# First hand-synchronised version: GroupNorm, three interleaved GRU and conv line scans with fp16 hi/lo products, 1x1 combine and residual

A Trainium2 kernel in raw Bass, reviewed for correctness before it was run.

## The reference

~~~python
import numpy as np
import jax
import jax.numpy as jnp
def _softmax(x, axis=-1):
    return jax.nn.softmax(x, axis=axis)
def _gelu(x):
    return jax.nn.gelu(x, approximate=True)
def _silu(x):
    return jax.nn.silu(x)
def _sigmoid(x):
    return jax.nn.sigmoid(x)
def _layernorm(x, axis=-1, eps=1e-05):
    m = jnp.mean(x, axis=axis, keepdims=True)
    v = jnp.var(x, axis=axis, keepdims=True)
    return (x - m) / jnp.sqrt(v + eps)
def _scatter_add(tgt, idx, src, axis=0):
    return tgt.at[idx].add(src)
def _segment_sum(src, seg, n):
    return jax.ops.segment_sum(src, seg, n)
kernel_name = 'mk_conv_preact_d1_conv_nchw256_r2_446599'
def setup_inputs(seed: int=0):
    np.random.seed(seed)
    _w = jnp.asarray
    def _rec_inputs():
        import jax
        import jax.numpy as jnp
        _gk = jax.random.key(seed)
        x = 7.22e-05 + 1 * jax.random.normal(jax.random.fold_in(_gk, 1), (8, 128, 32, 32), jnp.float32)
        return x
    x = _rec_inputs()
    def _L0_conv_setup():
        import jax, jax.numpy as jnp
        import numpy as np
        from jax import lax
        B, C, H, W = (8, 128, 32, 32)
        def _conv1d(x, w, b):
            y = lax.conv_general_dilated(x, w, (1,), ((1, 1),), dimension_numbers=('NCH', 'OIH', 'NCH'))
            return y + b[None, :, None]
        def _gru_step(x, h, wih, whh):
            gi = x @ wih.T
            gh = h @ whh.T
            ir, iz, i_n = jnp.split(gi, 3, axis=-1)
            hr, hz, h_n = jnp.split(gh, 3, axis=-1)
            r = jax.nn.sigmoid(ir + hr)
            z = jax.nn.sigmoid(iz + hz)
            n = jnp.tanh(i_n + r * h_n)
            return (1.0 - z) * n + z * h
        def _direction(xs, wih, whh, cw, cb):
            T, b, c, L = xs.shape
            def step(h, xr):
                xi = xr.transpose(0, 2, 1).reshape(b * L, c)
                out = _gru_step(xi, h, wih, whh)
                ctx = out.reshape(b, L, c).transpose(0, 2, 1)
                h_new = jnp.tanh(_conv1d(ctx, cw, cb)).transpose(0, 2, 1).reshape(b * L, c)
                return (h_new, ctx)
            h0 = jnp.zeros((b * L, c), xs.dtype)
            _, ctxs = lax.scan(step, h0, xs)
            return ctxs
        key = jax.random.key(seed)
        ks = jax.random.split(key, 20)
        s = 1.0 / np.sqrt(C)
        d = {'x': jax.random.normal(ks[0], (B, C, H, W), jnp.float32)}
        names = ['d', 'u', 'l', 'r']
        for i, nm in enumerate(names):
            d[f'wih_{nm}'] = jax.random.normal(ks[1 + 4 * i], (3 * C, C), jnp.float32) * s
            d[f'whh_{nm}'] = jax.random.normal(ks[2 + 4 * i], (3 * C, C), jnp.float32) * s
            d[f'cw_{nm}'] = jax.random.normal(ks[3 + 4 * i], (C, C, 3), jnp.float32) * s
            d[f'cb_{nm}'] = jnp.zeros((C,), jnp.float32)
        d['w_comb'] = jax.random.normal(ks[17], (C, 4 * C), jnp.float32) * (1.0 / np.sqrt(4 * C))
        d['b_comb'] = jnp.zeros((C,), jnp.float32)
        return d
    _L0_conv_all = _L0_conv_setup()
    _L0_conv_in = {k: v for k, v in _L0_conv_all.items() if k in ('wih_d', 'whh_d', 'cw_d', 'cb_d', 'wih_u', 'whh_u', 'cw_u', 'cb_u', 'wih_l', 'whh_l', 'cw_l', 'cb_l', 'wih_r', 'whh_r', 'cw_r', 'cb_r', 'w_comb', 'b_comb')}
    del _L0_conv_all
    return {'x': x, 'L0_conv_wih_d': _L0_conv_in['wih_d'], 'L0_conv_whh_d': _L0_conv_in['whh_d'], 'L0_conv_cw_d': _L0_conv_in['cw_d'], 'L0_conv_cb_d': _L0_conv_in['cb_d'], 'L0_conv_wih_u': _L0_conv_in['wih_u'], 'L0_conv_whh_u': _L0_conv_in['whh_u'], 'L0_conv_cw_u': _L0_conv_in['cw_u'], 'L0_conv_cb_u': _L0_conv_in['cb_u'], 'L0_conv_wih_l': _L0_conv_in['wih_l'], 'L0_conv_whh_l': _L0_conv_in['whh_l'], 'L0_conv_cw_l': _L0_conv_in['cw_l'], 'L0_conv_cb_l': _L0_conv_in['cb_l'], 'L0_conv_wih_r': _L0_conv_in['wih_r'], 'L0_conv_whh_r': _L0_conv_in['whh_r'], 'L0_conv_cw_r': _L0_conv_in['cw_r'], 'L0_conv_cb_r': _L0_conv_in['cb_r'], 'L0_conv_w_comb': _L0_conv_in['w_comb'], 'L0_conv_b_comb': _L0_conv_in['b_comb']}
def reference(x, L0_conv_wih_d, L0_conv_whh_d, L0_conv_cw_d, L0_conv_cb_d, L0_conv_wih_u, L0_conv_whh_u, L0_conv_cw_u, L0_conv_cb_u, L0_conv_wih_l, L0_conv_whh_l, L0_conv_cw_l, L0_conv_cb_l, L0_conv_wih_r, L0_conv_whh_r, L0_conv_cw_r, L0_conv_cb_r, L0_conv_w_comb, L0_conv_b_comb):
    import jax
    import jax.numpy as jnp
    def _L0_conv_ref(x, wih_d, whh_d, cw_d, cb_d, wih_u, whh_u, cw_u, cb_u, wih_l, whh_l, cw_l, cb_l, wih_r, whh_r, cw_r, cb_r, w_comb, b_comb):
        import jax, jax.numpy as jnp
        import numpy as np
        from jax import lax
        B, C, H, W = (8, 128, 32, 32)
        def _conv1d(x, w, b):
            y = lax.conv_general_dilated(x, w, (1,), ((1, 1),), dimension_numbers=('NCH', 'OIH', 'NCH'))
            return y + b[None, :, None]
        def _gru_step(x, h, wih, whh):
            gi = x @ wih.T
            gh = h @ whh.T
            ir, iz, i_n = jnp.split(gi, 3, axis=-1)
            hr, hz, h_n = jnp.split(gh, 3, axis=-1)
            r = jax.nn.sigmoid(ir + hr)
            z = jax.nn.sigmoid(iz + hz)
            n = jnp.tanh(i_n + r * h_n)
            return (1.0 - z) * n + z * h
        def _direction(xs, wih, whh, cw, cb):
            T, b, c, L = xs.shape
            def step(h, xr):
                xi = xr.transpose(0, 2, 1).reshape(b * L, c)
                out = _gru_step(xi, h, wih, whh)
                ctx = out.reshape(b, L, c).transpose(0, 2, 1)
                h_new = jnp.tanh(_conv1d(ctx, cw, cb)).transpose(0, 2, 1).reshape(b * L, c)
                return (h_new, ctx)
            h0 = jnp.zeros((b * L, c), xs.dtype)
            _, ctxs = lax.scan(step, h0, xs)
            return ctxs
        b, c, h, w = x.shape
        xs_h = x.transpose(2, 0, 1, 3)
        ctx_above = _direction(xs_h, wih_d, whh_d, cw_d, cb_d).transpose(1, 2, 0, 3)
        ctx_below = _direction(xs_h[::-1], wih_u, whh_u, cw_u, cb_u)[::-1].transpose(1, 2, 0, 3)
        xs_w = x.transpose(3, 0, 1, 2)
        _unused_left = _direction(xs_w, wih_l, whh_l, cw_l, cb_l)
        ctx_left = _direction(xs_w[::-1], wih_r, whh_r, cw_r, cb_r)[::-1].transpose(1, 2, 3, 0)
        ctx_right = jnp.zeros_like(ctx_left)
        context_map = jnp.concatenate([ctx_above, ctx_below, ctx_left, ctx_right], axis=1)
        out = jnp.einsum('bchw,oc->bohw', context_map, w_comb) + b_comb[None, :, None, None]
        return out
    def _gn(v, G=32, eps=1e-05):
        B_, C_, H_, W_ = v.shape
        g = v.reshape(B_, G, C_ // G, H_, W_)
        m = jnp.mean(g, axis=(2, 3, 4), keepdims=True)
        s = jnp.var(g, axis=(2, 3, 4), keepdims=True)
        return ((g - m) / jnp.sqrt(s + eps)).reshape(v.shape)
    def _ln_c(v, eps=1e-06):
        m = jnp.mean(v, axis=1, keepdims=True)
        s = jnp.var(v, axis=1, keepdims=True)
        return (v - m) / jnp.sqrt(s + eps)
    def _ln_t(v, eps=1e-05):
        m = jnp.mean(v, axis=-1, keepdims=True)
        s = jnp.var(v, axis=-1, keepdims=True)
        return (v - m) / jnp.sqrt(s + eps)
    def _to_tokens(v):
        B_, C_, H_, W_ = v.shape
        return v.reshape(B_, C_, H_ * W_).transpose(0, 2, 1)
    def _from_tokens(t, like):
        B_, C_, H_, W_ = like.shape
        return t.transpose(0, 2, 1).reshape(B_, C_, H_, W_)
    x = x + _L0_conv_ref(_gn(x), L0_conv_wih_d, L0_conv_whh_d, L0_conv_cw_d, L0_conv_cb_d, L0_conv_wih_u, L0_conv_whh_u, L0_conv_cw_u, L0_conv_cb_u, L0_conv_wih_l, L0_conv_whh_l, L0_conv_cw_l, L0_conv_cb_l, L0_conv_wih_r, L0_conv_whh_r, L0_conv_cw_r, L0_conv_cb_r, L0_conv_w_comb, L0_conv_b_comb)
    return x
_drawn_inputs = setup_inputs
def setup_inputs(seed=0):
    import zlib
    import numpy as np
    out = dict(_drawn_inputs(seed))
    spreads = {'L0_conv_cb_d': (0.0, 0.1),
     'L0_conv_cb_u': (0.0, 0.272),
     'L0_conv_cb_l': (0.0, 0.1),
     'L0_conv_cb_r': (0.0, 0.1),
     'L0_conv_b_comb': (0.0, 0.1)}
    factors = {}
    for name, (base, spread) in spreads.items():
        noise = np.random.default_rng([zlib.crc32(name.encode()), seed]).standard_normal(out[name].shape)
        drawn = base * np.exp(spread * noise) if base else spread * noise
        out[name] = jnp.asarray(drawn.astype(out[name].dtype))
    for name, factor in factors.items():
        out[name] = (out[name] * factor).astype(out[name].dtype)
    return out
~~~

## The kernel

A first version; none has passed the check yet.

The kernel normalises x by group, then runs the three live directional scans (down, up, right-to-left) as one software pipeline, each direction trailing the one before it by one position. Every fp32 operand of the scan and combine products is split into a high and a low fp16 part with power-of-two scales, so that three fast fp16 products stand in for one fp32 product. ACT, DVE and PE each run a peeled first trip, a dynamic loop over steps 1 to 30 and two peeled closing trips, ordered only by per-direction counting semaphores. The unused left scan and the zero context block are dropped, and x is reloaded for the residual add.

~~~python
import concourse.bass as bass
import concourse.mybir as mybir
B, C, H, W = 8, 128, 32, 32
GROUPS = 32
GROUP_C = C // GROUPS
LINE = W
STEPS = H
COLS = B * LINE
PAD = LINE + 2
SPACE = H * W
DIRS = 3
GATES = 3
TAPS = 3
DIR_BLOCKS = 2 * GATES + TAPS
BLOCKS = DIRS * DIR_BLOCKS + DIRS
SETS = 2 * DIRS + 1
EPS = 1e-5
ACT_SCALE = 512.0
W_TOP = 2.0 ** 14
LEAST_MAX = 2.0 ** -100
HI, LO = 0, 1
OUT_COLS = 512
CHUNK_ROWS = OUT_COLS // W
CHUNKS_B = SPACE // OUT_COLS
RING = 4
HALF_B = B // 2
def build(nc, x_d, w_d, bias_d, out_d):
    from contextlib import ExitStack
    f32, f16, i32 = mybir.dt.float32, mybir.dt.float16, mybir.dt.int32
    ALU, ACT, AX = mybir.AluOpType, mybir.ActivationFunctionType, mybir.AxisListType
    with ExitStack() as ctx:
        def sb(name, shape, dt):
            return ctx.enter_context(nc.sbuf_tensor(name, shape, dt))
        def sem(name):
            return ctx.enter_context(nc.semaphore(name))
        def per_dir(name):
            return [sem(f"{name}_{k}") for k in range(DIRS)]
        ctx_store = [sb(f"ctx_store_{k}", [C, 2, STEPS, B, PAD], f16) for k in range(DIRS)]
        x_rows = sb("x_rows", [C, 2, H, B, W], f16)
        x_cols = sb("x_cols", [C, 2, W, B, H], f16)
        w_parts = sb("w_parts", [C, 2, BLOCKS, C], f16)
        rz = [sb(f"rz_{k}", [C, 2, COLS], f32) for k in range(DIRS)]
        npre = [sb(f"npre_{k}", [C, COLS], f32) for k in range(DIRS)]
        nval = [sb(f"nval_{k}", [C, COLS], f32) for k in range(DIRS)]
        hval = [sb(f"hval_{k}", [C, COLS], f32) for k in range(DIRS)]
        blend = [sb(f"blend_{k}", [C, COLS], f32) for k in range(DIRS)]
        h_parts = [sb(f"h_parts_{k}", [C, 2, COLS], f16) for k in range(DIRS)]
        biases = sb("biases", [C, DIRS + 1], f32)
        absmax = sb("absmax", [C, SETS], f32)
        allmax = sb("allmax", [C, SETS], f32)
        pow2 = sb("pow2", [C, SETS], f32)
        w_scale = sb("w_scale", [C, SETS], f32)
        descale = sb("descale", [C, SETS], f32)
        group_avg = sb("group_avg", [C, C], f32)
        stats = sb("stats", [C, B, CHUNKS_B, 6], f32)
        meanvar = sb("meanvar", [C, B, 2], f32)
        gmean = sb("gmean", [C, B], f32)
        dev = sb("dev", [C, B], f32)
        gvar = sb("gvar", [C, B], f32)
        minus_half = sb("minus_half", [C, B], f32)
        inv_std = sb("inv_std", [C, B], f32)
        x_scale = sb("x_scale", [C, B], f32)
        x32 = ctx_store[0][:].rearrange("p a t b l -> p (a t b l)")[:, 0:2 * B * SPACE] \
            .bitcast(f32).rearrange("p (b h w) -> p b h w", b=B, h=H)
        w32 = ctx_store[1][:].rearrange("p a t b l -> p (a t b l)")[:, 0:2 * BLOCKS * C] \
            .bitcast(f32).rearrange("p (n c) -> p n c", n=BLOCKS)
        x_again = x_rows[:].rearrange("p a h b w -> p (a h b w)").bitcast(f32) \
            .rearrange("p (b s) -> p b s", b=B)
        y_sb = x_cols[:].rearrange("p a w b h -> p (a w b h)").bitcast(f32) \
            .rearrange("p (n s) -> p n s", n=B * CHUNKS_B)
        def bank(name):
            return ctx.enter_context(nc.psum_tensor(name, [C, 512], f32))
        rz_bank = [bank(f"rz_bank_{k}") for k in range(DIRS)]
        n_bank = [bank(f"n_bank_{k}") for k in range(DIRS)]
        conv_bank = [bank(f"conv_bank_{i}") for i in range(2)]
        y_bank = [rz_bank[0], n_bank[0], rz_bank[1], n_bank[1]]
        w_loaded = sem("w_loaded")
        bias_loaded = sem("bias_loaded")
        x_loaded = [sem(f"x_loaded_{b}") for b in range(B)]
        x_reloaded = [sem(f"x_reloaded_{b}") for b in range(B)]
        pool_built = sem("pool_built")
        stats_done = sem("stats_done")
        aggr_done = sem("aggr_done")
        mean_avg = sem("mean_avg")
        dve_chain = sem("dve_chain")
        spread_done = sem("spread_done")
        var_avg = sem("var_avg")
        var_eps = sem("var_eps")
        pow_done = sem("pow_done")
        x_normed = sem("x_normed")
        xrow_hi = sem("xrow_hi")
        xcol_hi = sem("xcol_hi")
        xrow_lo = sem("xrow_lo")
        xcol_lo = sem("xcol_lo")
        max_done = sem("max_done")
        allmax_done = sem("allmax_done")
        scale_done = sem("scale_done")
        w_scaled = sem("w_scaled")
        w_hi_done = sem("w_hi_done")
        w_lo_done = sem("w_lo_done")
        pads_zero = sem("pads_zero")
        rz_ready = per_dir("rz_ready")
        n_ready = per_dir("n_ready")
        conv_ready = per_dir("conv_ready")
        sig_done = per_dir("sig_done")
        rh_done = per_dir("rh_done")
        npre_done = per_dir("npre_done")
        n_done = per_dir("n_done")
        diff_done = per_dir("diff_done")
        zdiff_done = per_dir("zdiff_done")
        ctx_done = per_dir("ctx_done")
        ctx_hi_done = per_dir("ctx_hi_done")
        ctx_lo_done = per_dir("ctx_lo_done")
        h_done = per_dir("h_done")
        h_hi_done = per_dir("h_hi_done")
        h_lo_done = per_dir("h_lo_done")
        y_ready = sem("y_ready")
        y_biased = sem("y_biased")
        y_summed = sem("y_summed")
        y_stored = sem("y_stored")
        def line(k, step):
            return step if k == 0 else STEPS - 1 - step
        def lagged(t, j, lag):
            return (j - lag) % DIRS, t + (j - lag) // DIRS
        def exists(step, last=STEPS - 1):
            return not isinstance(step, int) or 0 <= step <= last
        def is_first(step):
            return isinstance(step, int) and step == 0
        def blocks(eng, block):
            for j in range(DIRS):
                block(0, j)
            with eng.Fori(1, STEPS - 1) as t:
                for j in range(DIRS):
                    block(t, j)
            for t in (STEPS - 1, STEPS):
                for j in range(DIRS):
                    block(t, j)
        def w_block(part, k, n):
            return w_parts[:, part, k * DIR_BLOCKS + n, :]
        def gate_scale(k):
            return descale[:, k:k + 1]
        def conv_scale(k):
            return descale[:, DIRS + k:DIRS + k + 1]
        block = ctx.enter_context(nc.Block())
        @block.sync
        def _(sp):
            sp.dma_start(w32, w_d.rearrange("p (n c) -> p n c", n=BLOCKS)).then_inc(w_loaded, 16)
            sp.dma_start(biases[:], bias_d).then_inc(bias_loaded, 16)
            for b in range(B):
                sp.dma_start(x32[:, b, :, :], x_d[b, :, :, :]).then_inc(x_loaded[b], 16)
            sp.wait_ge(n_ready[0], STEPS)
            sp.wait_ge(n_ready[1], STEPS)
            for b in range(B):
                sp.dma_start(x_again[:, b, :], x_d[b, :, :, :].rearrange("c h w -> c (h w)")) \
                    .then_inc(x_reloaded[b], 16)
            for c in range(B * CHUNKS_B):
                b, part = divmod(c, CHUNKS_B)
                sp.wait_ge(y_summed, c + 1)
                sp.dma_start(out_d[b, :, part * CHUNK_ROWS:(part + 1) * CHUNK_ROWS, :]
                             .rearrange("c h w -> c (h w)"), y_sb[:, c, :]) \
                    .then_inc(y_stored, 16)
            sp.wait_ge(y_stored, 16 * B * CHUNKS_B)
        @block.gpsimd
        def _(pool):
            nc.gpsimd.memset(minus_half[:], -0.5)
            nc.gpsimd.memset(group_avg[:], 1.0 / GROUP_C).then_inc(pool_built, 1)
            groups = group_avg[:].rearrange("p (g c) -> p g c", g=GROUPS)
            pool.wait_ge(pool_built, 1)
            nc.gpsimd.affine_select(out=groups, in_=groups, compare_op=ALU.is_ge, fill=0.0, base=0,
                                    pattern=[[-GROUP_C, GROUPS], [0, GROUP_C]],
                                    channel_multiplier=1).then_inc(pool_built, 1)
            pool.wait_ge(pool_built, 2)
            nc.gpsimd.affine_select(out=groups, in_=groups, compare_op=ALU.is_ge, fill=0.0,
                                    base=GROUP_C - 1, pattern=[[GROUP_C, GROUPS], [0, GROUP_C]],
                                    channel_multiplier=-1).then_inc(pool_built, 1)
            ends = ctx_store[2][:, :, :, :, 0:PAD:PAD - 1].rearrange("p a t b e -> p (a t) b e")
            nc.gpsimd.memset(ends, 0.0).then_inc(pads_zero, 1)
            pool.wait_ge(max_done, SETS)
            nc.gpsimd.partition_all_reduce(allmax[:], absmax[:], C, bass.bass_isa.ReduceOp.max) \
                .then_inc(allmax_done, 1)
            done = 0
            for s, (lo, hi) in enumerate(WEIGHT_SETS):
                pool.wait_ge(w_hi_done, s + 1)
                nc.gpsimd.tensor_tensor(out=w_parts[:, LO, lo:hi, :], in0=w32[:, lo:hi, :],
                                        in1=w_parts[:, HI, lo:hi, :], op=ALU.subtract) \
                    .then_inc(w_lo_done, 1)
                if s in (2, 5):
                    half = s // 3
                    pool.wait_ge(var_eps, half + 1)
                    hb = slice(half * HALF_B, (half + 1) * HALF_B)
                    nc.gpsimd.tensor_tensor(out=inv_std[:, hb], in0=gvar[:, hb], in1=minus_half[:, hb],
                                            op=ALU.pow).then_inc(pow_done, 1)
            for b in range(B):
                pool.wait_ge(xrow_lo, b + 1)
                nc.gpsimd.tensor_copy(x_cols[:, LO, :, b, :],
                                      x_rows[:, LO, :, b, :].rearrange("p h w -> p w h")) \
                    .then_inc(xcol_lo, 1)
            pool.wait_ge(w_lo_done, SETS)
            pool.wait_ge(xcol_hi, B)
            for k in (0, 1):
                ends = ctx_store[k][:, :, :, :, 0:PAD:PAD - 1].rearrange("p a t b e -> p (a t) b e")
                nc.gpsimd.memset(ends, 0.0).then_inc(pads_zero, 1)
        @block.scalar
        def _(act):
            act.wait_ge(w_loaded, 16)
            act.wait_ge(scale_done, 1)
            for s, (lo, hi) in enumerate(WEIGHT_SETS):
                nc.scalar.activation(w32[:, lo:hi, :], w32[:, lo:hi, :], ACT.Copy,
                                     scale=w_scale[:, s:s + 1]).then_inc(w_scaled, 1)
            for s, (lo, hi) in enumerate(WEIGHT_SETS):
                act.wait_ge(w_scaled, s + 1)
                nc.scalar.activation(w_parts[:, HI, lo:hi, :], w32[:, lo:hi, :], ACT.Copy) \
                    .then_inc(w_hi_done, 1)
            for b in range(B):
                act.wait_ge(x_normed, b + 1)
                nc.scalar.activation(x_rows[:, HI, :, b, :], x32[:, b, :, :], ACT.Copy) \
                    .then_inc(xrow_hi, 1)
                nc.scalar.activation(x_cols[:, HI, :, b, :],
                                     x32[:, b, :, :].rearrange("p h w -> p w h"), ACT.Copy) \
                    .then_inc(xcol_hi, 1)
            act.wait_ge(bias_loaded, 16)
            act.wait_ge(xrow_lo, B)
            act.wait_ge(pads_zero, DIRS)
            def steps(t, j):
                k, s = lagged(t, j, 2)
                if exists(s, STEPS - 2):
                    act.wait_ge(conv_ready[k], s + 1)
                    nc.scalar.activation(hval[k][:], conv_bank[k % 2][:, 0:COLS], ACT.Tanh,
                                         bias=biases[:, k:k + 1], scale=conv_scale(k)) \
                        .then_inc(h_done[k], 1)
                    act.wait_ge(h_done[k], s + 1)
                    nc.scalar.activation(h_parts[k][:, HI, :], hval[k][:], ACT.Copy, scale=ACT_SCALE) \
                        .then_inc(h_hi_done[k], 1)
                k, s = lagged(t, j, 1)
                if exists(s):
                    act.wait_ge(ctx_done[k], s + 1)
                    nc.scalar.activation(ctx_store[k][:, HI, line(k, s), :, 1:1 + LINE],
                                         blend[k][:].rearrange("p (b l) -> p b l", b=B),
                                         ACT.Copy, scale=ACT_SCALE).then_inc(ctx_hi_done[k], 1)
                k, s = lagged(t, j, 0)
                if exists(s):
                    act.wait_ge(rz_ready[k], s + 1)
                    nc.scalar.activation(rz[k][:].rearrange("p g c -> p (g c)"), rz_bank[k][:],
                                         ACT.Sigmoid, scale=gate_scale(k)).then_inc(sig_done[k], 1)
                    act.wait_ge(npre_done[k], s + 1)
                    nc.scalar.activation(nval[k][:], npre[k][:], ACT.Tanh).then_inc(n_done[k], 1)
            blocks(act, steps)
            for c in range(B * CHUNKS_B):
                act.wait_ge(y_ready, c + 1)
                nc.scalar.activation(y_sb[:, c, :], y_bank[c % RING][:], ACT.Identity,
                                     bias=biases[:, DIRS:DIRS + 1],
                                     scale=descale[:, 2 * DIRS:2 * DIRS + 1]).then_inc(y_biased, 1)
        @block.vector
        def _(dve):
            chained = [0]
            def chain(instruction):
                chained[0] += 1
                instruction.then_inc(dve_chain, 1)
                dve.wait_ge(dve_chain, chained[0])
            dve.wait_ge(w_loaded, 16)
            for s, (lo, hi) in enumerate(WEIGHT_SETS):
                nc.vector.tensor_reduce(out=absmax[:, s:s + 1], in_=w32[:, lo:hi, :].rearrange("p n c -> p (n c)"),
                                        axis=AX.X, op=ALU.max, apply_absolute_value=True).then_inc(max_done, 1)
            def image_stats(b):
                dve.wait_ge(x_loaded[b], 16)
                for i in range(CHUNKS_B):
                    rows = slice(i * CHUNK_ROWS, (i + 1) * CHUNK_ROWS)
                    nc.vector.bn_stats(out=stats[:, b, i, :],
                                       in_=x32[:, b, rows, :].rearrange("p h w -> p (h w)")) \
                        .then_inc(stats_done, 1)
                dve.wait_ge(stats_done, CHUNKS_B * (b + 1))
                nc.vector.bn_aggr(out=meanvar[:, b, :], in_=stats[:, b, :, :].rearrange("p i s -> p (i s)")) \
                    .then_inc(aggr_done, 1)
            def combine(half):
                hb = slice(half * HALF_B, (half + 1) * HALF_B)
                dve.wait_ge(mean_avg, half + 1)
                chain(nc.vector.tensor_copy(gmean[:, hb], conv_bank[0][:, hb]))
                chain(nc.vector.tensor_tensor(out=dev[:, hb], in0=meanvar[:, hb, 0], in1=gmean[:, hb],
                                              op=ALU.subtract))
                chain(nc.vector.tensor_tensor(out=dev[:, hb], in0=dev[:, hb], in1=dev[:, hb], op=ALU.mult))
                nc.vector.tensor_tensor(out=dev[:, hb], in0=dev[:, hb], in1=meanvar[:, hb, 1],
                                        op=ALU.add).then_inc(spread_done, 1)
                dve.wait_ge(var_avg, half + 1)
                nc.vector.tensor_scalar(gvar[:, hb], conv_bank[0][:, B + half * HALF_B:B + (half + 1) * HALF_B],
                                        EPS, None, ALU.add).then_inc(var_eps, 1)
                dve.wait_ge(pow_done, half + 1)
                chain(nc.vector.tensor_scalar(x_scale[:, hb], inv_std[:, hb], ACT_SCALE, None, ALU.mult))
            def normalise(b):
                nc.vector.tensor_scalar(x32[:, b, :, :].rearrange("p h w -> p (h w)"),
                                        x32[:, b, :, :].rearrange("p h w -> p (h w)"),
                                        gmean[:, b:b + 1], x_scale[:, b:b + 1],
                                        ALU.subtract, ALU.mult).then_inc(x_normed, 1)
            def x_lo(b):
                dve.wait_ge(xrow_hi, b + 1)
                nc.vector.tensor_tensor(out=x_rows[:, LO, :, b, :], in0=x32[:, b, :, :],
                                        in1=x_rows[:, HI, :, b, :], op=ALU.subtract).then_inc(xrow_lo, 1)
            image_stats(0)
            dve.wait_ge(allmax_done, 1)
            chain(nc.vector.tensor_scalar(allmax[:], allmax[:], LEAST_MAX, None, ALU.max))
            chain(nc.vector.tensor_scalar(pow2[:].bitcast(i32), allmax[:].bitcast(i32), 0x7F800000, None,
                                          ALU.bitwise_and))
            chain(nc.vector.tensor_scalar(descale[:], pow2[:], 1.0 / (W_TOP * ACT_SCALE), None, ALU.mult))
            chain(nc.vector.reciprocal(w_scale[:], pow2[:]))
            chained[0] += 1
            nc.vector.tensor_scalar(w_scale[:], w_scale[:], W_TOP, None, ALU.mult).then_inc(scale_done, 1)
            chained[0] -= 1
            for b in range(1, HALF_B):
                image_stats(b)
            combine(0)
            for b in range(HALF_B, B):
                image_stats(b)
                normalise(b - HALF_B)
                if b > HALF_B:
                    x_lo(b - HALF_B - 1)
            combine(1)
            for b in range(HALF_B, B):
                normalise(b)
                x_lo(b - 1)
            x_lo(B - 1)
            def steps(t, j):
                k, s = lagged(t, j, 1)
                if exists(s):
                    z = rz[k][:, 1, :]
                    if is_first(s):
                        dve.wait_ge(n_done[k], 1)
                        nc.vector.scalar_tensor_tensor(blend[k][:], nval[k][:], -1.0, z, ALU.mult,
                                                       ALU.mult).then_inc(zdiff_done[k], 1)
                    else:
                        dve.wait_ge(diff_done[k], s)
                        nc.vector.tensor_tensor(out=blend[k][:], in0=z, in1=blend[k][:],
                                                op=ALU.mult).then_inc(zdiff_done[k], 1)
                    dve.wait_ge(zdiff_done[k], s + 1)
                    nc.vector.tensor_tensor(out=blend[k][:], in0=blend[k][:], in1=nval[k][:],
                                            op=ALU.add).then_inc(ctx_done[k], 1)
                k2, s2 = lagged(t, j, 2)
                if exists(s2, STEPS - 2):
                    dve.wait_ge(h_hi_done[k2], s2 + 1)
                    nc.vector.scalar_tensor_tensor(h_parts[k2][:, LO, :], hval[k2][:], ACT_SCALE,
                                                   h_parts[k2][:, HI, :], ALU.mult,
                                                   ALU.subtract).then_inc(h_lo_done[k2], 1)
                if exists(s):
                    dve.wait_ge(ctx_hi_done[k], s + 1)
                    nc.vector.scalar_tensor_tensor(
                        ctx_store[k][:, LO, line(k, s), :, 1:1 + LINE],
                        blend[k][:].rearrange("p (b l) -> p b l", b=B), ACT_SCALE,
                        ctx_store[k][:, HI, line(k, s), :, 1:1 + LINE], ALU.mult,
                        ALU.subtract).then_inc(ctx_lo_done[k], 1)
                k, s = lagged(t, j, 0)
                if exists(s):
                    dve.wait_ge(n_ready[k], s + 1)
                    if is_first(s):
                        nc.vector.tensor_scalar(npre[k][:], n_bank[k][:, 0:COLS], gate_scale(k), None,
                                                ALU.mult).then_inc(npre_done[k], 1)
                    else:
                        dve.wait_ge(sig_done[k], s + 1)
                        nc.vector.scalar_tensor_tensor(npre[k][:], n_bank[k][:, COLS:2 * COLS],
                                                       gate_scale(k), rz[k][:, 0, :], ALU.mult,
                                                       ALU.mult).then_inc(rh_done[k], 1)
                        dve.wait_ge(rh_done[k], s)
                        nc.vector.scalar_tensor_tensor(npre[k][:], n_bank[k][:, 0:COLS], gate_scale(k),
                                                       npre[k][:], ALU.mult,
                                                       ALU.add).then_inc(npre_done[k], 1)
                        dve.wait_ge(n_done[k], s + 1)
                        nc.vector.tensor_tensor(out=blend[k][:], in0=hval[k][:], in1=nval[k][:],
                                                op=ALU.subtract).then_inc(diff_done[k], 1)
            blocks(dve, steps)
            for c in range(B * CHUNKS_B):
                b, part = divmod(c, CHUNKS_B)
                dve.wait_ge(y_biased, c + 1)
                if part == 0:
                    dve.wait_ge(x_reloaded[b], 16)
                nc.vector.tensor_tensor(out=y_sb[:, c, :], in0=y_sb[:, c, :],
                                        in1=x_again[:, b, part * OUT_COLS:(part + 1) * OUT_COLS],
                                        op=ALU.add).then_inc(y_summed, 1)
        @block.tensor
        def _(pe):
            pe.wait_ge(pool_built, 3)
            for half in range(2):
                hb = slice(half * HALF_B, (half + 1) * HALF_B)
                pe.wait_ge(aggr_done, (half + 1) * HALF_B)
                nc.tensor.matmul(conv_bank[0][:, hb], group_avg[:], meanvar[:, hb, 0], start=True,
                                 stop=True).then_inc(mean_avg, 1)
                pe.wait_ge(spread_done, half + 1)
                nc.tensor.matmul(conv_bank[0][:, B + half * HALF_B:B + (half + 1) * HALF_B], group_avg[:],
                                 dev[:, hb], start=True, stop=True).then_inc(var_avg, 1)
            def passes(out, k, n, parts, hi_or_lo, start=False, stop=False):
                last = nc.tensor.matmul(out, w_block(HI, k, n), parts(hi_or_lo), start=start,
                                        stop=stop and hi_or_lo == LO, skip_group_check=True)
                if hi_or_lo == HI:
                    last = nc.tensor.matmul(out, w_block(LO, k, n), parts(HI), start=False, stop=False,
                                            skip_group_check=True)
                return last
            def input_products(k, s):
                first = is_first(s)
                store = x_cols if k == 2 else x_rows
                def x_parts(part):
                    return store[:, part, line(k, s), :, :].rearrange("p b l -> p (b l)")
                if not first:
                    pe.wait_ge(sig_done[k], s)
                for gate in range(2):
                    out = rz_bank[k][:, gate * COLS:(gate + 1) * COLS]
                    passes(out, k, gate, x_parts, HI, start=gate == 0)
                    last = passes(out, k, gate, x_parts, LO, stop=first and gate == 1)
                if first:
                    last.then_inc(rz_ready[k], 1)
                else:
                    pe.wait_ge(npre_done[k], s)
                passes(n_bank[k][:, 0:COLS], k, 2, x_parts, HI, start=True)
                last = passes(n_bank[k][:, 0:COLS], k, 2, x_parts, LO, stop=first)
                if first:
                    last.then_inc(n_ready[k], 1)
            def hidden_products(k, s):
                def parts(part):
                    return h_parts[k][:, part, :]
                pe.wait_ge(h_hi_done[k], s)
                for gate in range(2):
                    passes(rz_bank[k][:, gate * COLS:(gate + 1) * COLS], k, GATES + gate, parts, HI)
                pe.wait_ge(h_lo_done[k], s)
                for gate in range(2):
                    last = passes(rz_bank[k][:, gate * COLS:(gate + 1) * COLS], k, GATES + gate, parts, LO,
                                  stop=gate == 1)
                last.then_inc(rz_ready[k], 1)
                passes(n_bank[k][:, COLS:2 * COLS], k, GATES + 2, parts, HI)
                passes(n_bank[k][:, COLS:2 * COLS], k, GATES + 2, parts, LO, stop=True) \
                    .then_inc(n_ready[k], 1)
            def convolution(k, s):
                out = conv_bank[k % 2][:, 0:COLS].rearrange("p (b l) -> p b l", b=B)
                if k == 2:
                    pe.wait_ge(h_done[0], s + 1)
                elif not is_first(s):
                    pe.wait_ge(h_done[1 if k == 1 else 2], s)
                pe.wait_ge(ctx_hi_done[k], s + 1)
                for part in (HI, LO):
                    if part == LO:
                        pe.wait_ge(ctx_lo_done[k], s + 1)
                    for tap in range(TAPS):
                        last = passes(out, k, 2 * GATES + tap,
                                      lambda p: ctx_store[k][:, p, line(k, s), :, tap:tap + LINE],
                                      part, start=part == HI and tap == 0, stop=tap == TAPS - 1)
                last.then_inc(conv_ready[k], 1)
            def steps(t, j):
                k, s = lagged(t, j, 0)
                if exists(s) and not is_first(s):
                    hidden_products(k, s)
                k, s = lagged(t, j, -1)
                if exists(s):
                    input_products(k, s)
                k, s = lagged(t, j, 1)
                if exists(s, STEPS - 2):
                    convolution(k, s)
            pe.wait_ge(w_lo_done, SETS)
            pe.wait_ge(xrow_lo, B)
            pe.wait_ge(xcol_lo, B)
            pe.wait_ge(xcol_hi, B)
            pe.wait_ge(var_eps, 2)
            input_products(0, 0)
            blocks(pe, steps)
            def chunk_part(c, k, start, stop):
                b, part = divmod(c, CHUNKS_B)
                rows = slice(part * CHUNK_ROWS, (part + 1) * CHUNK_ROWS)
                out = y_bank[c % RING][:].rearrange("p (h w) -> p h w", h=CHUNK_ROWS)
                def ctx_part(p):
                    if k == 2:
                        cells = slice(1 + part * CHUNK_ROWS, 1 + (part + 1) * CHUNK_ROWS)
                        return ctx_store[2][:, p, :, b, cells].rearrange("p w h -> p h w")
                    return ctx_store[k][:, p, rows, b, 1:1 + LINE]
                wk = DIRS * DIR_BLOCKS + k
                nc.tensor.matmul(out, w_parts[:, HI, wk, :], ctx_part(HI), start=start, stop=False,
                                 skip_group_check=True)
                nc.tensor.matmul(out, w_parts[:, LO, wk, :], ctx_part(HI), start=False, stop=False,
                                 skip_group_check=True)
                return nc.tensor.matmul(out, w_parts[:, HI, wk, :], ctx_part(LO), start=False, stop=stop,
                                        skip_group_check=True)
            for k in range(DIRS - 1):
                pe.wait_ge(ctx_lo_done[k], STEPS)
            for c0 in range(0, B * CHUNKS_B, RING):
                for c in range(c0, c0 + RING):
                    if c >= RING:
                        pe.wait_ge(y_biased, c - RING + 1)
                    chunk_part(c, 0, True, False)
                    chunk_part(c, 1, False, False)
                if c0 == 0:
                    pe.wait_ge(ctx_lo_done[2], STEPS)
                for c in range(c0, c0 + RING):
                    chunk_part(c, 2, False, True).then_inc(y_ready, 1)
def _weight_sets():
    gates = [(k * DIR_BLOCKS, k * DIR_BLOCKS + 2 * GATES) for k in range(DIRS)]
    convs = [(k * DIR_BLOCKS + 2 * GATES, (k + 1) * DIR_BLOCKS) for k in range(DIRS)]
    return gates + convs + [(DIRS * DIR_BLOCKS, BLOCKS)]
WEIGHT_SETS = _weight_sets()
def kernel(**inputs):
    import numpy as np
    import concourse.bacc as bacc
    from concourse.bass_utils import run_bass_kernel_spmd
    blocks = []
    for d in ("d", "u", "r"):
        blocks.append(np.asarray(inputs[f"L0_conv_wih_{d}"]).T)
        blocks.append(np.asarray(inputs[f"L0_conv_whh_{d}"]).T)
        blocks.append(np.asarray(inputs[f"L0_conv_cw_{d}"]).transpose(1, 2, 0).reshape(C, TAPS * C))
    blocks.append(np.asarray(inputs["L0_conv_w_comb"]).T.reshape(DIRS + 1, C, C)[:DIRS]
                  .transpose(1, 0, 2).reshape(C, DIRS * C))
    arrays = {
        "x": np.ascontiguousarray(inputs["x"]),
        "weights": np.ascontiguousarray(np.concatenate(blocks, axis=1)),
        "biases": np.ascontiguousarray(np.stack(
            [np.asarray(inputs[n]) for n in ("L0_conv_cb_d", "L0_conv_cb_u", "L0_conv_cb_r", "L0_conv_b_comb")],
            axis=1)),
    }
    nc = bacc.Bacc("TRN2", target_bir_lowering=False, num_devices=1)
    aps = [nc.dram_tensor(f"{n}_dram", a.shape, mybir.dt.from_np(a.dtype), kind="ExternalInput").ap()
           for n, a in arrays.items()]
    out = nc.dram_tensor("out_dram", (B, C, H, W), mybir.dt.float32, kind="ExternalOutput").ap()
    build(nc, *aps, out)
    return run_bass_kernel_spmd(nc, [{f"{n}_dram": a for n, a in arrays.items()}], core_ids=[0]).results[0]["out_dram"]
~~~

## The check

The check is the build for the chip, then a run in the instruction-level simulator with its race detector on. The run must end, and the outputs must be finite and agree with the reference within bounds. The ways it can end:

A. it passes
B. a data race: two accesses to the same memory (SBUF, PSUM or DRAM) that nothing orders, a PSUM bank conflict among them
C. a semaphore race: a wait that different increments can meet, or an increment or clear that is not ordered with a wait and can change what the wait sees
D. deadlock or hang: instructions wait on each other for ever, whether the build finds the cycle, the simulator stops, or the run times out
E. NaN or inf turns up in an output or on the way
F. wrong values: finite, but they differ from the reference by more than the check allows
G. a read of memory that was never written or still holds another tile's data, or an access out of bounds
H. the build refuses the kernel: no space, an operand or instruction that the hardware rules do not allow, or a check of the builder such as low-precision accumulation
I. the chip stops the program with an error

## The review, before the run

**Space and aliases.** SBUF per partition is 3×34816 for `ctx_store`, 2×32768 for the x stores, 15360 for weights and about 23 KB for the rest. That is roughly 208.2 KB in bytes against about 212,800 usable, so it fits. The eight PSUM tensors take all eight banks. `x32` uses 16384 of the 17408 fp16 cells of `ctx_store[0]`, and `w32` uses 7680 of `ctx_store[1]`. Both are dead before the pad memsets, through `pool.wait_ge(w_lo_done, SETS)`, `xrow_lo` and `pool.wait_ge(xcol_hi, B)`. ACT waits `pads_zero` ≥ 3 before its first context write. Safe.

**Setup.** `stats_done`, `aggr_done`, `spread_done`, `var_eps` and `pow_done` match their waits for both halves. PE's second mean matmul follows DVE's read of the first variance, because `aggr_done` ≥ 8 comes later on DVE. The `dve_chain` counts agree. Each x load has its own semaphore. Safe.

**PSUM.** In `rz_bank` only gate 0 starts the group. By the Trainium skill's PSUM page, that start clears the written bits of the whole bank, so gate 1 and the upper half of `n_bank` overwrite first and then add. Reuse is held by `sig_done[k]` ≥ s and `npre_done[k]` ≥ s. Directions 0 and 2 alternate on `conv_bank[0]` through `h_done`. Safe.

**Deadlock.** Number an item n = 3s+k. The convolution of n sits at PE position n+1. It needs `ctx_hi`, `ctx_lo` and at latest the hidden tanh of n−1, all reachable at ACT/DVE position n+1. No cycle found. `n_ready` reaches 32, as SP expects, and `rh_done` counts s at step s.

**Numerics.** Scaled weights stay below 2^15, normalised x is near 2560 at most, and the descales match. The tap, line and weight orders match the reference.

**The peeled first step: least trust.** `is_first` is true only for a Python integer, but the loop `with eng.Fori(1, STEPS - 1) as t` passes a symbolic value. `lagged(t, 0, 1)` gives k = 2, s = t−1. At t = 0 this is −1 and is skipped. At t = 1 it is step 0 of direction 2, inside the dynamic loop. Directions 0 and 1 meet their step 0 at t = 0, where s is the integer 0. Direction 2 does not.

Its first blend therefore takes the general branch. `dve.wait_ge(diff_done[k], s)` becomes a wait for 0 and orders nothing. The next instruction computes `blend[2] = z * blend[2]`. Two things are wrong with it:

- `z` is `rz[2][:, 1, :]`, written by ACT's sigmoid of (2,0). The first-step path at lag 0 waits only `n_ready[2]`, never `sig_done[2]`. DVE's latest wait on ACT is `ctx_hi_done[1]` ≥ 1, which precedes that sigmoid in ACT order. The write and the read are unordered. The following add also reads `nval[2]` with no wait on `n_done[2]`.
- `blend[2]` has never been written. The lag-0 first path writes only `npre[2]`, and `diff_done[2]` is first incremented at step 1. The multiply is therefore a read of memory that was never written.

ACT starts the sigmoid right after the context copy that releases DVE. DVE still has the low context part and `npre[2]` to do, about 0.7 to 0.9 µs. The sigmoid should therefore be on record when DVE makes its unordered read. An access check then reports the race before, or at the same instruction as, the read of never-written memory.

The other `is_first` uses are sound. PE's input products and the convolutions of directions 0 and 1 meet step 0 as an integer. The convolution of direction 2 does not ask.

**Remaining doubt.** The builder might refuse `pow` on GpSimd or Copy with a per-partition scale. The NaN check might also fire before the race check.

Chances: A 0.03, B 0.48, C 0.03, D 0.03, E 0.23, F 0.02, G 0.12, H 0.05, I 0.01.

Forecast: B

## The result

The version failed with a data race.

~~~text
RaceCondition: Single-core race (core 0)
READ(rz_2) without proper synchronization with prior op WRITE(rz_2) which is Activation instruction #39, but this READ is only synchronized with Activation instructions through #38.
Prior Instruction I-223 : ACT Activation wait:S[rz_ready_2]>=1 out=[dt.float32@rz_2_set:[[512, 128], [1, 512]]] in=[dt.float32@rz_bank_2_set:[[512, 128], [1, 512]], 0, dt.float32@descale_set+2:[[7, 128], [1, 1]], 0] func=ActivationFunctionType.Sigmoid  update:S[sig_done_2]++1
Current Instruction I-497 : DVE TensorTensor wait:S[diff_done_2]>=R[DVE_tmp_494] out=[dt.float32@blend_2_set:[[256, 128], [1, 256]]] in=[dt.float32@rz_2_set+256:[[512, 128], [1, 256]], dt.float32@blend_2_set:[[256, 128], [1, 256]]] op=AluOpType.mult  update:S[zdiff_done_2]++1
~~~

## The repair

A later version passed the same check. Against the failing version:

~~~diff
--- before.py
+++ after.py
@@ -119,7 +119,7 @@
         y_summed = sem("y_summed")
         y_stored = sem("y_stored")
         def line(k, step):
-            return step if k == 0 else STEPS - 1 - step
+            return step if k == 0 else step * -1 + (STEPS - 1)
         def lagged(t, j, lag):
             return (j - lag) % DIRS, t + (j - lag) // DIRS
         def exists(step, last=STEPS - 1):
@@ -127,9 +127,10 @@
         def is_first(step):
             return isinstance(step, int) and step == 0
         def blocks(eng, block):
-            for j in range(DIRS):
-                block(0, j)
-            with eng.Fori(1, STEPS - 1) as t:
+            for t in (0, 1):
+                for j in range(DIRS):
+                    block(t, j)
+            with eng.Fori(2, STEPS - 1) as t:
                 for j in range(DIRS):
                     block(t, j)
             for t in (STEPS - 1, STEPS):
~~~

## Which parts matter

Each of these was run through the same check:

- only the part of the repair at lines 122 to 122 (from `return step if k == 0 else STEPS - 1 - step`) of the failing version: failed with a data race, as before
- only the part of the repair at lines 130 to 132 (from `for j in range(DIRS):`) of the failing version: passed the check

## Why

The fault is the split between peeled trips and the dynamic loop in `blocks`. It sits together with `return isinstance(step, int) and step == 0`, which can only be true for a Python integer. The failing version peels t = 0 alone and then enters `with eng.Fori(1, STEPS - 1) as t:`.

`lagged(t, 0, 1)` returns k = 2 and s = t − 1. At t = 0 that is −1, and `exists` skips it. Step 0 of direction 2 at lag 1 therefore falls at t = 1, the first trip of the dynamic loop, where s is symbolic. `is_first(s)` is false and the general branch is emitted. Directions 0 and 1 reach their step 0 at lag 1 with t = 0, so they take the first-step branch.

The general branch issues `dve.wait_ge(diff_done[k], s)`. The message prints it as `wait:S[diff_done_2]>=R[DVE_tmp_494]`, a register threshold. On the first trip s = 0, so the wait passes at once. DVE then reads `rz[2][:, 1, :]`, which is `rz_2_set+256` in the message.

The message's numbers can be counted out on ACT:

- Setup issues 7 weight scalings, 7 high-part copies and 16 x copies, which is 30.
- t = 0, j = 0 adds the sigmoid and tanh of direction 0 (31, 32).
- t = 0, j = 1 adds the context copy of direction 0, then the sigmoid and tanh of direction 1 (33 to 35).
- t = 0, j = 2 adds the hidden tanh and high copy of direction 0 (36, 37), the context copy of direction 1 (38) and the sigmoid of direction 2 (39).

DVE's last wait on ACT before the read is `dve.wait_ge(ctx_hi_done[k], s + 1)` for direction 1, which covers instruction 38. For step 0 of direction 2, DVE's lag-0 code waits only for `n_ready[2]`, an increment from PE. Nothing covers instruction 39, which is what the tool reports.

The same branch has two further defects, which the run did not report:

- `blend[2]` is an input of the multiply. The general path relies on the subtraction that increments `diff_done[2]` to fill it, and for direction 2 that first runs at step 1. At step 0 nothing has written it before the multiply reads it.
- The following add reads `nval[2]` without a wait on `n_done[2]`.

The cure is at lines 130 to 132, where `for t in (0, 1):` is peeled and the loop becomes `eng.Fori(2, STEPS - 1)`. At t = 1 the step of direction 2 at lag 1 is now the integer 0. DVE waits `n_done[2]` ≥ 1, which ACT raises with the tanh that follows the sigmoid. It then computes `blend` from `nval` and `z` alone. Inside the loop s is at least 1 at every lag, so no symbolic step is ever the first.

This part alone passed the check. It cures the fault, since it restores both the missing order and the arithmetic for a zero initial state. Adding only a wait on `sig_done[2]` would order the reported pair but leave the unwritten `blend[2]` as an input (not run).

Line 122 has nothing to do with the failure. `step * -1 + (STEPS - 1)` is the same value as `STEPS - 1 - step`, and with that part alone the version failed with a data race as before.

The runs do not settle what would have been reported next, because the check stopped at the first race.

## On a chip

The fault would do harm on a chip. The Trainium skill's overview page says engines run independently and that unsynchronised access to the same memory is a real hazard, so DVE could use `rz[2]` before the sigmoid lands. By the code, `blend[2]` would enter the multiply with whatever bytes lie there and corrupt the whole direction 2 scan even under lucky timing; no chip run is shown.

## The review in hindsight

The forecast was right and named the same pair of accesses. The deciding step was setting the type test in `is_first` against `lagged(t, 0, 1)`, and seeing that step 0 of direction 2 lands at t = 1, inside the dynamic loop. The second step was naming DVE's latest wait on ACT, `ctx_hi_done[1]` ≥ 1, and noting that the sigmoid comes after it. The message's "through #38" and "#39" are these two instructions.

The least supported step was the choice of which fault is reported first. It rested on "about 0.7 to 0.9 µs" of DVE work, a figure given without working. The missing order can be read from the program alone, but which fault is reported first was argued from an estimate. The review left E at 0.23 and was open about that doubt.

## What to carry to other kernels

When a software pipeline is peeled by hand, compute for each lane and lag the trip on which its step 0 falls, and peel every trip up to and including the latest of them (here t = 0 and t = 1). A test that recognises the first step only for Python integers fails silently once the step is a loop variable, and a wait for the step count then becomes a wait for 0. For such a slip, look for what the general branch reads on its first trip: here both a producer's order and a buffer's first write were missing, so a wait alone would not have mended it.
